# A change to a kernel

A Trainium2 kernel in raw Bass. Each change is traced through the code before it is run; then its result is given, and at the end why.

## The inputs

From the reference program:

~~~python
kernel_name = 'mk_gnn_preln_d4_gnn_r32_41b06c'
~~~

The reference program's inputs, by name, type and shape:

~~~text
x: float32 [3125, 96]
src: int32 [103125]
dst: int32 [103125]
edge_attr_64: float32 [103125, 64]
edge_weight: float32 [103125]
L1_gnn_W_e: float32 [256, 96]
L1_gnn_b_e: float32 [96]
L1_gnn_W_n: float32 [256, 96]
L1_gnn_b_n: float32 [96]
L2_gnn_W1: float32 [96, 96]
L2_gnn_b1: float32 [96]
L2_gnn_W2: float32 [96, 96]
L2_gnn_b2: float32 [96]
L2_gnn_gn1_w: float32 [96]
L2_gnn_gn1_b: float32 [96]
L2_gnn_gn1_a: float32 [96]
L2_gnn_gn2_w: float32 [96]
L2_gnn_gn2_b: float32 [96]
L2_gnn_gn2_a: float32 [96]
L3_gnn_W1: float32 [96, 96]
L3_gnn_b1: float32 [96]
L3_gnn_W2: float32 [96, 96]
L3_gnn_b2: float32 [96]
~~~

## The kernel

This version passes the check below. Parts that the changes do not touch are left out, as marked.

~~~python
# ... lines 1 to 7 stand in the diff
P = 128
N, D, E, DE = 3125, 96, 103125, 64
NT = -(-N // P)
NP = NT * P
LAST = N - (NT - 1) * P
ET = 896
EG = ET // P
WIN = 8
NW = NP // WIN
# ... lines 17 to 23 stand in the diff
ETC = TCLAMP + 16
K_STEPS, ALPHA, BETA = 10, 0.1, 0.9
THETA = BETA ** K_STEPS + ALPHA * sum(BETA ** i for i in range(K_STEPS))
LN_EPS = 1e-5
USCALE = 64.0
RING = 5
EVAC0 = 7
LOSCALE = 2048.0
class Scope:
    def __init__(self, nc, ctx, stage):
        self.nc, self.ctx, self.stage = nc, ctx, stage
    def sb(self, name, shape, dt):
        return self.ctx.enter_context(self.nc.sbuf_tensor(f"{self.stage}_{name}", shape, dt))
    def ps(self, name, shape, dt=F32):
        return self.ctx.enter_context(self.nc.psum_tensor(f"{self.stage}_{name}", shape, dt))
    def sem(self, name):
        return self.ctx.enter_context(self.nc.semaphore(f"{self.stage}_{name}"))
class Chain:
    def __init__(self, eng, sem):
        self.eng, self.sem, self.n = eng, sem, 0
    def __call__(self, ins):
# ... lines 45 to 56 stand in the diff
        rowno = m.sb("rowno", [P, P], F32)
        colno = m.sb("colno", [P, P], F32)
        ident = m.sb("ident", [P, P], F32)
        ones = m.sb("ones", [P, P], F32)
        spread = m.sb("spread", [P, 2, EG, P], F32)
        up = m.sb("up", [P, ET], F32)
        down = m.sb("down", [P, ET], F32)
        low = m.sb("low", [P, QG], F32)
        high = m.sb("high", [P, QG], F32)
        below = m.sb("below", [P, ET], F32)
        touch = m.sb("touch", [P, ET], F32)
        tileI = rowsI[:, :, :].rearrange("p c e -> p (c e)")[:, 0:ETC]
        left = spread[:, 0, :, :].rearrange("p c e -> p (c e)")[:, 0:ETC]
        r1 = m.sb("r1", [P, QG], F32)
        r2 = m.sb("r2", [P, QG], F32)
        bounds = m.sb("bounds", [P, QG, 2], F32)
        boundsI = m.sb("boundsI", [P, QG, 2], I32)
        bc = m.ps("bc", [P, 4, 512])
        s_in = [m.sem(f"edges_loaded{i}") for i in range(4)]
# ... lines 76 to 81 stand in the diff
        block = ctx.enter_context(nc.Block())
        @block.sync
        def _(sp):
            sp.dma_start(rowsI[:, :, :], dst_rows.rearrange("(c p) e -> p c e", p=P)).then_inc(s_in[0], 16)
# ... lines 86 to 94 stand in the diff
                           allow_small_or_imprecise_dtypes=True).then_inc(s_iota, 1)
            nc.gpsimd.iota(rowno[:, :], pattern=[[0, P]], base=0, channel_multiplier=1,
                           allow_small_or_imprecise_dtypes=True).then_inc(s_iota, 1)
            nc.gpsimd.iota(up[:, :], pattern=[[1, ET]], base=1, channel_multiplier=0,
                           allow_small_or_imprecise_dtypes=True).then_inc(s_iota, 1)
            nc.gpsimd.iota(down[:, :], pattern=[[-1, ET]], base=ET, channel_multiplier=0,
                           allow_small_or_imprecise_dtypes=True).then_inc(s_iota, 1)
            nc.gpsimd.iota(low[:, 0:QG - 1], pattern=[[WIN * P, QG - 1]], base=0, channel_multiplier=WIN,
                           allow_small_or_imprecise_dtypes=True).then_inc(s_iota, 1)
            nc.gpsimd.iota(high[:, 0:QG - 1], pattern=[[WIN * P, QG - 1]], base=WIN, channel_multiplier=WIN,
                           allow_small_or_imprecise_dtypes=True).then_inc(s_iota, 1)
            nc.gpsimd.iota(low[:, QG - 1:QG], pattern=[[0, 1]], base=0, channel_multiplier=P,
                           allow_small_or_imprecise_dtypes=True).then_inc(s_iota, 1)
            nc.gpsimd.iota(high[:, QG - 1:QG], pattern=[[0, 1]], base=P, channel_multiplier=P,
                           allow_small_or_imprecise_dtypes=True).then_inc(s_iota, 1)
        @block.tensor
        def _(pe):
            for b in range(2):
                pe.wait_ge(s_diag, b + 1)
                flat = spread[:, b, :, :].rearrange("p c e -> p (c e)")
                for h in range(2):
                    pe.matmul(bc[:, 2 * b + h, 0:ET // 2], ones[:, :], flat[:, h * ET // 2:(h + 1) * ET // 2],
                              start=True, stop=True).then_inc(s_bc, 1)
        @block.vector
        def _(dve):
            do = Chain(dve, s_v)
            dve.wait_ge(s_iota, 8)
            do(nc.vector.tensor_tensor(ident[:, :], rowno[:, :], colno[:, :], ALU.is_equal))
            do(nc.vector.memset(ones[:, :], 1.0))
            dve.wait_ge(s_in[0], 16)
            do(nc.vector.tensor_reduce(least[:, :], rowsI[:, :, :], AX.X, ALU.min))
            nc.vector.tensor_tensor(spread[:, 0, :, :], ident[:, :].unsqueeze(1).to_broadcast([P, EG, P]),
                                    least[:, :].unsqueeze(2).to_broadcast([P, EG, P]), ALU.mult).then_inc(s_diag, 1)
# ... lines 128 to 133 stand in the diff
                    cols = slice(h * ET // 2, (h + 1) * ET // 2)
                    do(nc.vector.tensor_scalar(below[:, cols], bc[:, h, 0:ET // 2], high[:, q:q + 1], None,
                                               ALU.is_lt))
                    do(nc.vector.scalar_tensor_tensor(touch[:, cols], bc[:, 2 + h, 0:ET // 2], low[:, q:q + 1],
                                                      below[:, cols], ALU.is_ge, ALU.mult))
                do(nc.vector.tensor_tensor(below[:, :], touch[:, :], down[:, :], ALU.mult))
                do(nc.vector.tensor_reduce(r1[:, q:q + 1], below[:, :], AX.X, ALU.max))
                do(nc.vector.tensor_tensor(touch[:, :], touch[:, :], up[:, :], ALU.mult))
                do(nc.vector.tensor_reduce(r2[:, q:q + 1], touch[:, :], AX.X, ALU.max))
# ... lines 143 to 150 stand in the diff
            do(nc.vector.tensor_scalar(tileI, srcI[:, :], 7, None, ALU.logical_shift_right))
            do(nc.vector.tensor_scalar(srcI[:, :], srcI[:, :], P - 1, None, ALU.bitwise_and))
            do(nc.vector.scalar_tensor_tensor(key[:, :], dstI[:, :], float(NT), tileI, ALU.mult, ALU.add))
            do(nc.vector.tensor_copy(smod[:, :], srcI[:, :]))
            dve.wait_ge(s_in[3], 16)
            do(nc.vector.tensor_copy(wpart[:, 0, :], weight[:, :]))
            do(nc.vector.tensor_tensor(left, weight[:, :], wpart[:, 0, :], ALU.subtract))
            do(nc.vector.tensor_copy(wpart[:, 1, :], left))
            do(nc.vector.tensor_tensor(left, left, wpart[:, 1, :], ALU.subtract))
            do(nc.vector.tensor_copy(wpart[:, 2, :], left))
def build_matrices(nc, tab_d, key, smod, wpart, CT, indeg, C_d, W_d):
    with ExitStack() as ctx:
        m = Scope(nc, ctx, "build")
        tab = m.sb("tab", [4, NW // 4, 2], I32)
        colsM = m.sb("colsM", [P, WC, CH], F16)
        colsS = m.sb("colsS", [P, P, CH], F16)
        wbase = m.sb("wbase", [P, NW], F32)
        ident = m.sb("ident16", [P, P], F16)
        rowh = m.sb("rowh", [P, P], F16)
        kw = m.sb("kw", [P, 3, CH], F16)
        M = m.sb("M", [P, 3, WC, CH], BF16)
        S = m.sb("S", [P, 3, 4, P, CH], BF16)
# ... lines 173 to 175 left out
        tp = m.ps("tp", [P, 2, 8, P], F16)
        s_const = m.sem("constants_made")
        s_tab = m.sem("table_loaded")
        s_key = m.sem("window_keys")
        s_hot = m.sem("source_onehots")
# ... lines 181 to 187 left out
        s_tp = m.sem("tile_transposed")
# ... lines 189 to 193 left out
        def _(pool):
            small = dict(allow_small_or_imprecise_dtypes=True)
            for k in range(NT):
                nc.gpsimd.iota(colsM[:, k * WIN:(k + 1) * WIN, :], pattern=[[NT, WIN], [0, CH]], base=k,
                               channel_multiplier=0, **small).then_inc(s_const, 1)
# ... lines 199 to 313 left out
def layernorm_relu(nc, do, act_do, x, out, stat, scratch, eps=LN_EPS):
# ... lines 315 to 325 left out
def propagate(nc, x_in, CT, indeg, x_out_d):
    with ExitStack() as ctx:
# ... lines 328 to 340 left out
        acc = m.ps("acc", [P, RING, 512])
# ... lines 342 to 349 left out
        s_acc = m.sem("products_done")
# ... lines 351 to 411 left out
        def _(act):
# ... lines 413 to 417 left out
            def step(nxt, n):
                for k in range(NT + 1):
                    if k < NT:
                        act.wait_ge(s_acc, n + k + 1)
                        nc.scalar.activation(lo[:, k % RING, :], acc[:, k % RING, D:2 * D], ACT.Copy,
                                             scale=1.0 / LOSCALE).then_inc(s_lo, 1)
                        if nxt is not None:
                            act.wait_ge(s_new, n + k + 1)
                            nc.scalar.activation(U[:, nxt, k, 0, :], v[:, k % RING, :], ACT.Copy).then_inc(s_hi, 1)
                    if k >= 1 and nxt is not None:
                        act.wait_ge(s_d, n + k)
                        nc.scalar.activation(U[:, nxt, k - 1, 1, :], d[:, (k - 1) % RING, :], ACT.Copy,
                                             scale=LOSCALE).then_inc(s_u, 1)
# ... lines 431 to 436 left out
        def _(pe):
            pe.sem_inc(s_lo, RING)
            pe.sem_inc(s_s, RING)
            pe.wait_ge(s_one, 1)
            for k in range(NT):
                for t in range(NT):
                    mm = pe.matmul(deg[:, k:k + 1], CT[:, t, k * P:(k + 1) * P], one[:, :],
                                   start=(t == 0), stop=(t == NT - 1))
            mm.then_inc(s_deg, 1)
            def step(cur, n):
                for k in range(NT):
                    pe.wait_ge(s_lo, n + k + 1)
                    pe.wait_ge(s_s, n + k + 1)
                    for t in range(NT):
                        if k == 0:
                            pe.wait_ge(s_u, n + t + 1)
                        mm = pe.matmul(acc[:, k % RING, 0:2 * D], CT[:, t, k * P:(k + 1) * P],
                                       U[:, cur, t, :, :].rearrange("p a f -> p (a f)"),
                                       start=(t == 0), stop=(t == NT - 1))
                    mm.then_inc(s_acc, 1)
            with pe.Fori(0, K_STEPS - 2, 2) as i:
                for b in range(2):
# ... lines 459 to 471 stand in the diff
        Pn = m.sb("Pn", [P, NT, D2], F32)
        Qf = m.sb("Qf", [P, NT, D2], F32)
        tp = m.ps("tp", [P, 2, 512])
        prod = m.ps("prod", [P, 2, 512])
        s_x = m.sem("x_loaded")
        s_w = m.sem("weights_loaded")
        s_c = m.sem("iotas_made")
# ... lines 479 to 483 left out
        s_tp = m.sem("h_turned")
        s_hT = m.sem("turned_h_out")
# ... lines 486 to 491 left out
        def _(sp):
            sp.dma_start(x[:, :, :], x_in.rearrange("(k p) f -> p k f", p=P)).then_inc(s_x, 16)
            for i, (w, b) in enumerate(((We, be), (Wn, bn))):
                sp.dma_start(W[:, 0, i * D:(i + 1) * D], w[0:D, :]).then_inc(s_w, 16)
                sp.dma_start(W[:, 1, i * D:(i + 1) * D], w[D:2 * D, :]).then_inc(s_w, 16)
                sp.dma_start(bias[:, i * D:(i + 1) * D],
                             b.rearrange("(o f) -> o f", o=1).to_broadcast([P, D])).then_inc(s_w, 16)
            sp.wait_ge(s_P, NT)
            sp.dma_start(P_d.rearrange("(k p) f -> p k f", p=P), Pn[:, :, :]).then_inc(s_st, 16)
            sp.wait_ge(s_st, 16)
        @block.gpsimd
        def _(pool):
            nc.gpsimd.iota(colno[:, :], pattern=[[1, P]], base=0, channel_multiplier=0,
                           allow_small_or_imprecise_dtypes=True).then_inc(s_c, 1)
            nc.gpsimd.iota(rowno[:, :], pattern=[[0, P]], base=0, channel_multiplier=1,
                           allow_small_or_imprecise_dtypes=True).then_inc(s_c, 1)
        @block.vector
        def _(dve):
            do = Chain(dve, s_v)
            def root():
                dve.sem_inc(s_var, 1)
                dve.wait_ge(s_root, 1)
            dve.wait_ge(s_c, 2)
            nc.vector.tensor_tensor(ident[:, :], rowno[:, :], colno[:, :], ALU.is_equal).then_inc(s_id, 1)
            dve.wait_ge(s_x, 16)
            layernorm_relu(nc, do, root, x[:, :, :], h[:, :, :], stat, Qf[:, :, 0:D])
            dve.sem_inc(s_h, 1)
            do(nc.vector.tensor_tensor(x[:, :, :], x[:, :, :], h[:, :, :], ALU.add))
            dve.wait_ge(s_w, 96)
            for k in range(NT):
                dve.wait_ge(s_P, k + 1)
                nc.vector.tensor_tensor(Qf[:, k, :], prod[:, k % 2, D2:2 * D2], bias[:, :], ALU.add).then_inc(s_Q, 1)
# ... lines 524 to 530 left out
        def _(act):
            act.wait_ge(s_var, 1)
            nc.scalar.sqrt(stat[:, 2, :], stat[:, 1, :]).then_inc(s_root, 1)
            for k in range(NT):
                act.wait_ge(s_tp, k + 1)
                nc.scalar.activation(hT[:, k % 2, :], tp[0:D, k % 2, 0:P], ACT.Copy).then_inc(s_hT, 1)
                act.wait_ge(s_pr, k + 1)
                nc.scalar.activation(Pn[:, k, :], prod[:, k % 2, 0:D2], ACT.Copy).then_inc(s_P, 1)
        @block.tensor
        def _(pe):
# ... lines 541 to 543 left out
            for k in range(NT + 1):
                if k < NT:
                    if k >= 2:
                        pe.wait_ge(s_hT, k - 1)
                    pe.transpose(tp[0:D, k % 2, 0:P], h[:, k, :], ident[:, :]).then_inc(s_tp, 1)
                if k >= 1:
                    pe.wait_ge(s_hT, k)
                    if k >= 3:
# ... lines 552 to 601 stand in the diff
        s_abs = m.sem("magnitudes_made")
        s_e = m.sem("exponentials_made")
        s_l = m.sem("logarithms_made")
# ... lines 605 to 619 stand in the diff
            sp.dma_start(tab[:, :, :], tab_d[(QG - 1) * P:(QG - 1) * P + NT, :].rearrange("(o q) b -> o q b", o=1)).then_inc(s_tab, 16)
            sp.dma_start(dstI[:, :], dst_cols).then_inc(s_dst, 16)
            sp.dma_start(ew[:, :], w_cols).then_inc(s_ew, 16)
# ... lines 623 to 740 stand in the diff
            do(nc.vector.reciprocal(cnt, cnt))
            do(nc.vector.tensor_tensor(agg[:, :, 0:D], agg[:, :, 0:D], cnt.unsqueeze(2).to_broadcast([P, NT, D]), ALU.mult))
            nc.vector.tensor_tensor(x[:, :, :], x[:, :, :], agg[:, :, 0:D], ALU.add).then_inc(s_fin, 1)
# ... lines 744 to 856 stand in the diff
        C = m.sb("C", [P, NT, NT, P], F16)
        x = m.sb("x", [P, NT, D], F32)
        h = m.sb("h", [P, NT, D], F32)
        cv = m.sb("cv", [P, NT, D], F32)
        U = m.sb("U", [P, NT, 3, D], BF16)
        ident = m.sb("ident", [P, P], F32)
# ... lines 863 to 872 left out
        tp = m.ps("tp", [P, 2, 512])
        acc = m.ps("acc", [P, 4, 512])
# ... lines 875 to 878 left out
        s_c = m.sem("iotas_made")
# ... lines 880 to 885 left out
        s_tp = m.sem("h_turned")
        s_hT = m.sem("turned_h_out")
# ... lines 888 to 892 left out
        s_acc = m.sem("aggregates_done")
# ... lines 894 to 904 left out
        def _(sp):
            sp.dma_start(x[:, :, :], x_in.rearrange("(k p) f -> p k f", p=P)).then_inc(s_x, 16)
# ... lines 907 to 1030 left out
    holder, last, uses, loads = [None] * slots, [None] * slots, [], []
# ... lines 1032 to 1038 left out
        last[s] = u
        uses.append((j, s, not hit))
    return uses, loads
def weighted_gcn(nc, x_in, W_d, wdeg, layers, out):
    RW = 12
    orders = (list(range(NT)), list(range(NT))[::-1])
    uses, loads = stream_plan(orders, RW)
    with ExitStack() as ctx:
# ... lines 1047 to 1050 left out
        V = m.sb("V", [P, NT, D], F32)
        ident = m.sb("ident", [P, P], F32)
        colno = m.sb("colno", [P, P], F32)
        W = m.sb("W", [D, 2, D], F32)
        bias = m.sb("bias", [P, 2, D], F32)
# ... lines 1056 to 1060 left out
        tp = m.ps("tp", [P, 2, 512])
        acc = m.ps("acc", [P, 4, 512])
# ... lines 1063 to 1065 left out
        s_c = m.sem("iotas_made")
# ... lines 1067 to 1070 left out
        s_tp = m.sem("h_turned")
        s_hT = m.sem("turned_h_out")
        s_pr = m.sem("hV_done")
        s_V = m.sem("scaled_made")
        s_acc = m.sem("aggregates_done")
        s_o = m.sem("conv_tiles_made")
        s_exp = m.sem("exponentials_wanted")
        s_e = m.sem("exponentials_made")
# ... lines 1079 to 1102 left out
        def _(dve):
# ... lines 1104 to 1140 left out
            dve.sem_inc(s_exp, 1)
            do(nc.vector.tensor_tensor(x[:, :, :], x[:, :, :], h[:, :, :], ALU.add))
            dve.wait_ge(s_e, 1)
            do(nc.vector.tensor_reduce(tot, V[:, :, :], AX.X, ALU.add))
            dve.sem_inc(s_exp, 1)
            dve.wait_ge(s_e, 2)
            nc.vector.tensor_tensor(x[:, :, :], x[:, :, :], stat[:, 2, :].unsqueeze(2).to_broadcast([P, NT, D]),
                                    ALU.subtract).then_inc(s_fin, 1)
        @block.scalar
        def _(act):
# ... lines 1151 to 1154 left out
            for i in range(NL):
                for k in range(NT):
                    act.wait_ge(s_tp, i * NT + k + 1)
                    nc.scalar.activation(hT[:, k % 2, :], tp[0:D, k % 2, 0:P], ACT.Copy).then_inc(s_hT, 1)
            act.wait_ge(s_exp, 1)
            nc.scalar.activation(V[:, :, :], h[:, :, :], ACT.Exp).then_inc(s_e, 1)
            act.wait_ge(s_exp, 2)
            nc.scalar.activation(stat[:, 2, :], stat[:, 1, :], ACT.Ln).then_inc(s_e, 1)
        @block.tensor
        def _(pe):
            pe.wait_ge(s_par, 16 * 2 * NL)
            seen = {}
            for i in range(NL):
                base = i * NT
                pe.wait_ge(s_h, i + 1)
                for k in range(NT):
                    if k >= 2:
                        pe.wait_ge(s_V, base + k - 1)
                    pe.transpose(tp[0:D, k % 2, 0:P], h[:, k, :], ident[:, :]).then_inc(s_tp, 1)
                    pe.wait_ge(s_hT, base + k + 1)
                    pe.matmul(tp[:, k % 2, P:P + D], hT[:, k % 2, :], W[:, i, :], start=True, stop=True).then_inc(s_pr, 1)
                for n in range(NT):
# ... lines 1177 to 1182 left out
                    for k in range(NT):
                        if n == 0:
                            pe.wait_ge(s_V, base + k + 1)
                        mm = pe.matmul(acc[:, n % 4, 0:D], ring[:, s, k, :], V[:, k, :],
                                       start=(k == 0), stop=(k == NT - 1))
                    mm.then_inc(s_acc, 1)
def gnn(nc, x, src_cols, dst_cols, dst_rows, attr, w_cols, We, be, Wn, bn, W1, b1, W2, b2,
        g1w, g1b, g1a, g2w, g2b, g2a, V1, c1, V2, c2, out):
# ... lines 1191 to 1196 stand in the diff
        o = Scope(nc, outer, "all6")
        indeg = o.sb("indeg", [P, NT * 5], F32)
        CT = o.sb("CT", [P, NT, NP], F16)
        with ExitStack() as ctx:
            m = Scope(nc, ctx, "all7")
# ... lines 1202 to 1214 stand in the diff
           L2_gnn_W1, L2_gnn_b1, L2_gnn_W2, L2_gnn_b2, L2_gnn_gn1_w, L2_gnn_gn1_b, L2_gnn_gn1_a,
           L2_gnn_gn2_w, L2_gnn_gn2_b, L2_gnn_gn2_a, L3_gnn_W1, L3_gnn_b1, L3_gnn_W2, L3_gnn_b2):
    import numpy as np
# ... lines 1218 to 1224 left out
    def columns(a):
        return np.ascontiguousarray(a.reshape(ET, P)[:ETC].T)
    dst_p = padded(dst, ET * P, NO_NODE)
    arrays = {
        "x": padded(x, NP),
# ... lines 1230 to 1249 left out
~~~

## The check

Each version is built for the chip and then run in the instruction-level simulator with its race detector on. The run must end, and the outputs must be finite and agree with the reference within bounds. A version can fail by a data race, a semaphore race, a deadlock, NaN or inf, wrong values, a read of memory that it has not written, or a refusal by the build. The simulator fills memory that was never written with NaN and refuses most reads of bytes that still belong to an earlier tile.

## Change 1, to the kernel above

~~~diff
--- before.py
+++ after.py
@@ -1,7 +1,8 @@
 from contextlib import ExitStack
 import concourse.bass as bass
 from concourse import mybir
-F32, F16, BF16, I32 = mybir.dt.float32, mybir.dt.float16, mybir.dt.bfloat16, mybir.dt.int32
+F32, F16, BF16 = mybir.dt.float32, mybir.dt.float16, mybir.dt.bfloat16
+I32, I16 = mybir.dt.int32, mybir.dt.int16
 ALU = mybir.AluOpType
 ACT = mybir.ActivationFunctionType
 AX = mybir.AxisListType
@@ -17,7 +18,7 @@
 WPT = P // WIN
 WC = WIN * NT
 CH = 4
-ECH = 6
+SE = 6
 NO_NODE = 4000
 QG = 5
 TCLAMP = -(-E // P)
@@ -45,12 +46,13 @@
         self.n += 1
         ins.then_inc(self.sem, 1)
         self.eng.wait_ge(self.sem, self.n)
-def edge_ranges(nc, src_cols, dst_cols, dst_rows, w_cols, tab_d, key, smod, wpart):
+def edge_ranges(nc, src_cols, dst_cols, dst_rows, w_cols, tab_d, row_d, key, smod, wpart):
     with ExitStack() as ctx:
         m = Scope(nc, ctx, "ranges")
         srcI = m.sb("srcI", [P, ETC], I32)
         dstI = m.sb("dstI", [P, ETC], I32)
         rowsI = m.sb("rowsI", [P, EG, P], I32)
+        rows16 = m.sb("rows16", [P, EG, P], I16)
         weight = m.sb("weight", [P, ETC], F32)
         least = m.sb("least", [P, EG], F32)
         most = m.sb("most", [P, EG], F32)
@@ -76,6 +78,7 @@
         s_iota = m.sem("iotas_made")
         s_diag = m.sem("diagonals_made")
         s_bc = m.sem("bounds_broadcast")
+        s_r16 = m.sem("small_targets_made")
         s_bounds = m.sem("bounds_made")
         s_tab = m.sem("bounds_stored")
         s_v = m.sem("ranges_dve_chain")
@@ -86,9 +89,11 @@
             sp.dma_start(srcI[:, :], src_cols).then_inc(s_in[1], 16)
             sp.dma_start(dstI[:, :], dst_cols).then_inc(s_in[2], 16)
             sp.dma_start(weight[:, :], w_cols).then_inc(s_in[3], 16)
+            sp.wait_ge(s_r16, 1)
+            sp.dma_start(row_d.rearrange("o (c p e) -> p (o c) e", p=P, e=P), rows16[:, :, :]).then_inc(s_tab, 16)
             sp.wait_ge(s_bounds, 1)
             sp.dma_start(tab_d.rearrange("(q p) b -> p q b", p=P), boundsI[:, :, :]).then_inc(s_tab, 16)
-            sp.wait_ge(s_tab, 16)
+            sp.wait_ge(s_tab, 32)
         @block.gpsimd
         def _(pool):
             nc.gpsimd.iota(colno[:, :], pattern=[[1, P]], base=0, channel_multiplier=0,
@@ -128,6 +133,8 @@
             do(nc.vector.tensor_reduce(most[:, :], rowsI[:, :, :], AX.X, ALU.max))
             nc.vector.tensor_tensor(spread[:, 1, :, :], ident[:, :].unsqueeze(1).to_broadcast([P, EG, P]),
                                     most[:, :].unsqueeze(2).to_broadcast([P, EG, P]), ALU.mult).then_inc(s_diag, 1)
+            do(nc.vector.tensor_copy(rows16[:, :, :], rowsI[:, :, :]))
+            dve.sem_inc(s_r16, 1)
             dve.wait_ge(s_bc, 4)
             for q in range(QG):
                 for h in range(2):
@@ -143,8 +150,6 @@
             do(nc.vector.tensor_scalar(bounds[:, :, 0], r1[:, :], -1.0, float(ET), ALU.mult, ALU.add))
             do(nc.vector.tensor_scalar(bounds[:, :, 0], bounds[:, :, 0], float(TCLAMP), None, ALU.min))
             do(nc.vector.scalar_tensor_tensor(bounds[:, :, 1], bounds[:, :, 0], 1.0, r2[:, :], ALU.add, ALU.max))
-            do(nc.vector.scalar_tensor_tensor(bounds[:, QG - 1:QG, 1], bounds[:, QG - 1:QG, 0], float(ECH + 1),
-                                              r2[:, QG - 1:QG], ALU.add, ALU.max))
             nc.vector.tensor_copy(boundsI[:, :, :], bounds[:, :, :]).then_inc(s_bounds, 1)
             dve.wait_ge(s_in[1], 16)
             dve.wait_ge(s_in[2], 16)
@@ -459,13 +464,15 @@
                     step(b, i * NT + b * NT)
             step(0, (K_STEPS - 2) * NT)
             step(1, (K_STEPS - 1) * NT)
-def node_terms(nc, x_in, We, be, Wn, bn, P_d, x, Q3, ident, colno):
+def node_terms(nc, x_in, We, be, Wn, bn, P_d, x, Q3):
     D2 = 2 * D
     with ExitStack() as ctx:
         m = Scope(nc, ctx, "terms1")
         h = m.sb("h", [P, NT, D], F32)
         stat = m.sb("stat", [P, 3, NT], F32)
         rowno = m.sb("rowno", [P, P], F32)
+        colno = m.sb("colno", [P, P], F32)
+        ident = m.sb("ident", [P, P], F32)
         W = m.sb("W", [D, 2, D2], F32)
         bias = m.sb("bias", [P, D2], F32)
         hT = m.sb("hT", [D, 2, P], F32)
@@ -552,50 +559,46 @@
                         pe.wait_ge(s_Q, k - 2)
                     pe.matmul(prod[:, (k - 1) % 2, 0:2 * D2], hT[:, (k - 1) % 2, :],
                               W[:, :, :].rearrange("p s f -> p (s f)"), start=True, stop=True).then_inc(s_pr, 1)
-def gated_edges(nc, x_in, src_cols, dst_cols, w_cols, attr, We, be, Wn, bn, tab_d, P_d, x_out_d, wdeg):
+def gated_edges(nc, x_in, src_cols, dst_cols, w_cols, attr, We, be, Wn, bn, tab_d, row_d, P_d, x_out_d, wdeg):
     D2 = 2 * D
     with ExitStack() as ctx:
         m = Scope(nc, ctx, "layer1")
         x = m.sb("x", [P, NT, D], F32)
         Q3 = m.sb("Q3", [P, NT, 3, D2], BF16)
-        ident = m.sb("ident", [P, P], F32)
-        colno = m.sb("colno", [P, P], F32)
+        node_terms(nc, x_in, We, be, Wn, bn, P_d, x, Q3)
         agg = m.sb("agg", [P, NT, D + 2], F32)
-        node_terms(nc, x_in, We, be, Wn, bn, P_d, x, Q3, ident, colno)
-        srcs = m.sb("srcs", [P, 3, 2], I32)
         dstF = m.sb("dstF", [P, ETC], F32)
         dstI = m.sb("dstI", [P, ETC], I32)
         ew = m.sb("ew", [P, ETC], F32)
         tab = m.sb("tab", [1, NT, 2], I32)
-        jbase = m.sb("jbase", [P, NT], F32)
+        nodes = m.sb("nodes", [P, NP], F32)
+        nodeno = m.sb("nodeno", [P, NT], F32)
         Wa = m.sb("Wa", [DE, D2], F32)
-        zero = m.sb("zero", [P, P], BF16)
-        rel = m.sb("rel", [P, ECH], F32)
+        zero = m.sb("zero", [P, P], F32)
         count = m.sb("count", [P, NT], F32)
-        at = m.sb("at", [DE, 3, 2 * P], F32)
-        R = m.sb("R", [P, 3, 2, D2], F32)
-        hot = m.sb("hot", [P, 3, 2, P], F32)
-        hotT = m.sb("hotT", [P, 3, 2, P], BF16)
-        z = m.sb("z", [P, 3, 2, D2], F32)
-        y = m.sb("y", [P, 3, 2, D2], F32)
-        G = m.sb("G", [P, 3, 2, D + 2], F32)
-        zp = m.ps("zp", [P, 3, 512])
-        tp = m.ps("tp", [P, 512])
-        acc = m.ps("acc", [P, 512])
+        srcs = m.sb("srcs", [P, 2, SE], I32)
+        at = m.sb("at", [DE, 2, SE * P], F32)
+        rows = m.sb("rows", [P, 2, SE * P], I16)
+        R = m.sb("R", [P, 2, SE, D2], F32)
+        hot = m.sb("hot", [P, 2, SE, P], F32)
+        hotT = m.sb("hotT", [P, 2, SE, P], BF16)
+        z = m.sb("z", [P, 2, SE, D2], F32)
+        y = m.sb("y", [P, 2, SE, D2], F32)
+        G = m.sb("G", [P, 2, SE, D + 2], F32)
+        zp = [m.ps(f"zp{h}", [P, SE // 2, 512]) for h in range(2)]
+        acc = [m.ps(f"acc{h}", [P, 512]) for h in range(2)]
         s_c = m.sem("constants_made")
         s_tab = m.sem("ranges_loaded")
         s_dst = m.sem("targets_loaded")
         s_w = m.sem("weights_loaded")
         s_ew = m.sem("edge_weights_loaded")
-        s_at = [m.sem(f"attributes_loaded{k}") for k in range(3)]
-        s_ix = [m.sem(f"sources_loaded{k}") for k in range(3)]
-        s_R = [m.sem(f"source_terms_gathered{k}") for k in range(3)]
-        s_gs = m.sem("gathers_begun")
-        s_begun = m.sem("loads_begun")
-        s_rel = m.sem("relative_targets_made")
+        s_at = [m.sem(f"attributes_loaded{h}") for h in range(2)]
+        s_rows = [m.sem(f"target_rows_loaded{h}") for h in range(2)]
+        s_ix = [m.sem(f"sources_loaded{h}") for h in range(2)]
+        s_R = [m.sem(f"source_terms_gathered{h}") for h in range(2)]
+        s_taken = m.sem("waits_taken")
         s_hot = m.sem("onehots_made")
-        s_tp = m.sem("onehots_turned")
-        s_hT = m.sem("turned_onehots_out")
+        s_hT = m.sem("turned_onehots_made")
         s_att = m.sem("attribute_products_done")
         s_z = m.sem("z_summed")
         s_add = m.sem("z_out")
@@ -605,15 +608,15 @@
         s_ms = m.sem("gate_log_and_message_made")
         s_g = m.sem("gates_made")
         s_G = m.sem("gated_messages_made")
-        s_seg = m.sem("pair_aggregated")
-        s_agg = m.sem("node_tile_out")
+        s_seg = m.sem("step_aggregated")
+        s_acc = m.sem("sums_accumulated")
         s_v = m.sem("dve_chain")
         s_st = m.sem("x_stored")
         s_fin = m.sem("x_updated")
         block = ctx.enter_context(nc.Block())
         def ranges(eng, j):
             t0 = eng.value_load(tab[0:1, bass.ds(j, 1), 0:1], min_val=0, max_val=TCLAMP)
-            end = eng.value_load(tab[0:1, bass.ds(j, 1), 1:2], min_val=ECH + 1, max_val=TCLAMP + ECH + 1)
+            end = eng.value_load(tab[0:1, bass.ds(j, 1), 1:2], min_val=1, max_val=TCLAMP + 1)
             return t0, end
         @block.sync
         def _(sp):
@@ -623,118 +626,128 @@
             sp.dma_start(Wa[:, 0:D], We[2 * D:, :]).then_inc(s_w, 16)
             sp.dma_start(Wa[:, D:], Wn[2 * D:, :]).then_inc(s_w, 16)
             sp.wait_ge(s_tab, 16)
-            n = sp.alloc_register("sp_pairs")
+            n = sp.alloc_register("sp_steps")
             sp.reg_mov(n, 0)
-            def chunk(t):
-                c = sp.snap(n)
-                for k in range(3):
-                    sp.wait_ge(s_add, c + k + 1)
-                    sp.sem_inc(s_begun, 1)
-                    sp.dma_start(srcs[:, k, :], src_cols[:, bass.ds(t + 2 * k, 2)]).then_inc(s_ix[k], 16)
-                    sp.wait_ge(s_att, c + k + 1)
-                    sp.dma_start(at[:, k, :], attr[:, bass.ds(t * P + 2 * k * P, 2 * P)]).then_inc(s_at[k], 16)
-                sp.reg_add(n, n, 3)
             with sp.Fori(0, NT) as j:
                 t0, end = ranges(sp, j)
-                with sp.Fori(t0, end, ECH) as t:
-                    chunk(t)
+                with sp.Fori(t0, end, 2 * SE) as t:
+                    p = sp.snap(n)
+                    for h in range(2):
+                        first = t + h * SE
+                        sp.wait_ge(s_hT, p + h + 1)
+                        sp.sem_inc(s_taken, 1)
+                        sp.dma_start(rows[:, h, :], row_d[:, bass.ds(first * P, SE * P)].to_broadcast([P, SE * P])).then_inc(s_rows[h], 16)
+                        sp.wait_ge(s_att, p + h + 1)
+                        sp.sem_inc(s_taken, 1)
+                        sp.dma_start(at[:, h, :], attr[:, bass.ds(first * P, SE * P)]).then_inc(s_at[h], 16)
+                        sp.wait_ge(s_add, p + h + 1)
+                        sp.sem_inc(s_taken, 1)
+                        sp.dma_start(srcs[:, h, :], src_cols[:, bass.ds(first, SE)]).then_inc(s_ix[h], 16)
+                    sp.reg_add(n, n, 2)
             sp.wait_ge(s_fin, 1)
             sp.dma_start(x_out_d.rearrange("(k p) f -> p k f", p=P), x[:, :, :]).then_inc(s_st, 16)
             sp.wait_ge(s_st, 16)
         @block.gpsimd
         def _(pool):
-            nc.gpsimd.iota(jbase[:, :], pattern=[[P, NT]], base=0, channel_multiplier=0,
+            nc.gpsimd.iota(nodes[:, :], pattern=[[1, NP]], base=0, channel_multiplier=0,
                            allow_small_or_imprecise_dtypes=True).then_inc(s_c, 1)
-            nc.gpsimd.memset(zero[:, :], 0.0).then_inc(s_c, 1)
-            nc.gpsimd.memset(G[:, :, :, D + 1:D + 2], 1.0).then_inc(s_c, 1)
+            nc.gpsimd.iota(nodeno[:, :], pattern=[[P, NT]], base=0, channel_multiplier=1,
+                           allow_small_or_imprecise_dtypes=True).then_inc(s_c, 1)
             pool.wait_ge(s_tab, 16)
-            n = pool.alloc_register("pool_chunks")
-            pool.reg_mov(n, 0)
+            loads = pool.alloc_register("pool_loads")
+            pool.reg_mov(loads, 0)
             with pool.Fori(0, NT) as j:
                 t0, end = ranges(pool, j)
-                with pool.Fori(t0, end, ECH):
-                    pool.reg_add(n, n, 16)
-                    c = pool.snap(n)
-                    for k in range(3):
-                        pool.wait_ge(s_ix[k], c)
-                        pool.sem_inc(s_gs, 1)
-                        for u in range(2):
+                with pool.Fori(t0, end, 2 * SE):
+                    pool.reg_add(loads, loads, 16)
+                    loaded = pool.snap(loads)
+                    for h in range(2):
+                        pool.wait_ge(s_ix[h], loaded)
+                        pool.sem_inc(s_taken, 1)
+                        for u in range(SE):
                             nc.gpsimd.indirect_dma_start(
-                                R[:, k, u, :], None, P_d,
-                                bass.IndirectOffsetOnAxis(ap=srcs[:, k, u:u + 1], axis=0)).then_inc(s_R[k], 16)
+                                R[:, h, u, :], None, P_d,
+                                bass.IndirectOffsetOnAxis(ap=srcs[:, h, u:u + 1], axis=0)).then_inc(s_R[h], 16)
         @block.vector
         def _(dve):
             do = Chain(dve, s_v)
-            dve.wait_ge(s_c, 3)
+            nc.vector.memset(zero[:, :], 0.0).then_inc(s_c, 1)
+            nc.vector.memset(agg[:, :, :], 0.0).then_inc(s_c, 1)
+            nc.vector.memset(z[:, 1, :, :], 0.0).then_inc(s_c, 1)
+            nc.vector.memset(y[:, 1, :, :], 0.0).then_inc(s_c, 1)
+            nc.vector.memset(hot[:, 1, :, :], 0.0).then_inc(s_c, 1)
+            nc.vector.memset(G[:, :, :, :], 0.0).then_inc(s_c, 1)
+            dve.wait_ge(s_c, 8)
+            nc.vector.memset(G[:, :, :, D + 1:D + 2], 1.0).then_inc(s_c, 1)
             dve.wait_ge(s_dst, 16)
             do(nc.vector.tensor_copy(dstF[:, :], dstI[:, :]))
+            dve.wait_ge(s_c, 9)
             dve.wait_ge(s_ew, 16)
             dve.wait_ge(s_tab, 16)
-            n = dve.alloc_register("dve_pairs")
+            n = dve.alloc_register("dve_steps")
             dve.reg_mov(n, 0)
+            loads = dve.alloc_register("dve_loads")
+            dve.reg_mov(loads, 0)
             gathered = dve.alloc_register("dve_gathered")
             dve.reg_mov(gathered, 0)
-            def relative(t, j, c):
-                dve.wait_ge(s_hot, c + 1)
-                nc.vector.tensor_scalar(rel[:, :], dstF[:, bass.ds(t, ECH)], jbase[:, bass.ds(j, 1)], None,
-                                        ALU.subtract).then_inc(s_rel, 3)
-                dve.wait_ge(s_rel, c + 3)
-            def onehots(k, t, p):
-                dve.wait_ge(s_seg, p + 1)
-                nc.vector.tensor_copy(G[:, k, :, D:D + 1], ew[:, bass.ds(t + 2 * k, 2)].unsqueeze(2))
-                nc.vector.tensor_tensor(hot[:, k, :, :], colno[:, :].unsqueeze(1).to_broadcast([P, 2, P]),
-                                        rel[:, 2 * k:2 * k + 2].unsqueeze(2).to_broadcast([P, 2, P]),
+            last = dve.alloc_register("dve_last_node_tile")
+            dve.reg_mov(last, 0)
+            def turned(h, j, loaded):
+                dve.wait_ge(s_rows[h], loaded)
+                nc.vector.tensor_scalar(hotT[:, h, :, :].rearrange("p u e -> p (u e)"), rows[:, h, :],
+                                        nodeno[:, bass.ds(j, 1)], None, ALU.is_equal).then_inc(s_hT, 1)
+            def onehots(h, t, j):
+                nc.vector.tensor_copy(G[:, h, :, D:D + 1], ew[:, bass.ds(t + h * SE, SE)].unsqueeze(2))
+                nc.vector.tensor_tensor(hot[:, h, :, :],
+                                        nodes[:, bass.ds(j * P, P)].unsqueeze(1).to_broadcast([P, SE, P]),
+                                        dstF[:, bass.ds(t + h * SE, SE)].unsqueeze(2).to_broadcast([P, SE, P]),
                                         ALU.is_equal).then_inc(s_hot, 1)
-            def add(k, p, c):
+            def add(h, p, arrived):
                 dve.wait_ge(s_z, p + 1)
-                dve.wait_ge(s_R[k], c)
-                nc.vector.tensor_tensor(z[:, k, :, :], zp[:, k, 0:2 * D2].rearrange("p (u f) -> p u f", u=2),
-                                        R[:, k, :, :], ALU.add).then_inc(s_add, 1)
-            def logs(k, p):
-                dve.wait_ge(s_l, p + 1)
-                nc.vector.scalar_tensor_tensor(z[:, k, :, 0:D], z[:, k, :, 0:D], 0.0, y[:, k, :, 0:D],
-                                               ALU.min, ALU.subtract)
-                nc.vector.scalar_tensor_tensor(z[:, k, :, D:], z[:, k, :, D:], 0.0, y[:, k, :, D:],
-                                               ALU.max, ALU.add).then_inc(s_ms, 1)
-            def gated(k, p):
-                dve.wait_ge(s_g, p + 1)
-                nc.vector.tensor_tensor(G[:, k, :, 0:D], y[:, k, :, 0:D], z[:, k, :, D:],
+                dve.wait_ge(s_R[h], arrived)
+                nc.vector.tensor_tensor(z[:, h, :, :].rearrange("p (b u) f -> p b (u f)", b=SE // 2),
+                                        zp[h][:, :, 0:2 * D2],
+                                        R[:, h, :, :].rearrange("p (b u) f -> p b (u f)", b=SE // 2),
+                                        ALU.add).then_inc(s_add, 1)
+            def logs(h, p):
+                dve.wait_ge(s_l, p + 2)
+                nc.vector.scalar_tensor_tensor(z[:, h, :, D:], z[:, h, :, D:], 0.0, y[:, h, :, D:],
+                                               ALU.max, ALU.add)
+                nc.vector.scalar_tensor_tensor(z[:, h, :, 0:D], z[:, h, :, 0:D], 0.0, y[:, h, :, 0:D],
+                                               ALU.min, ALU.subtract).then_inc(s_ms, 1)
+            def gated(h, p):
+                dve.wait_ge(s_g, p + 2)
+                nc.vector.tensor_tensor(G[:, h, :, 0:D], y[:, h, :, 0:D], z[:, h, :, D:],
                                         ALU.mult).then_inc(s_G, 1)
+            def accumulate(h, p, j):
+                dve.wait_ge(s_seg, p + 3)
+                into = agg[:, bass.ds(j, 1), :]
+                nc.vector.tensor_tensor(into, into, acc[h][:, 0:D + 2].unsqueeze(1), ALU.add).then_inc(s_acc, 1)
             with dve.Fori(0, NT) as j:
                 t0, end = ranges(dve, j)
-                a = dve.snap(n)
-                dve.reg_add(gathered, gathered, 32)
-                now = dve.snap(gathered)
-                relative(t0, j, a)
-                for k in range(3):
-                    onehots(k, t0, a + k)
-                    if k >= 1:
-                        add(k - 1, a + (k - 1), now)
-                    if k >= 2:
-                        logs(k - 2, a + (k - 2))
-                        gated(k - 2, a + (k - 2))
-                with dve.Fori(t0 + ECH, end, ECH) as t:
-                    c = dve.snap(n) + 3
-                    before = dve.snap(gathered)
-                    dve.reg_add(gathered, gathered, 32)
-                    now = dve.snap(gathered)
-                    relative(t, j, c)
-                    for k in range(3):
-                        onehots(k, t, c + k)
-                        add((k + 2) % 3, c + (k - 1), before if k == 0 else now)
-                        logs((k + 1) % 3, c + (k - 2))
-                        gated((k + 1) % 3, c + (k - 2))
-                    dve.reg_add(n, n, 3)
-                b = dve.snap(n) + 3
-                add(2, b - 1, dve.snap(gathered))
-                logs(1, b - 2)
-                gated(1, b - 2)
-                logs(2, b - 1)
-                gated(2, b - 1)
-                dve.wait_ge(s_seg, b + 3)
-                nc.vector.tensor_copy(agg[:, bass.ds(j, 1), :], acc[:, 0:D + 2].unsqueeze(1)).then_inc(s_agg, 1)
-                dve.reg_add(n, n, 3)
-            dve.wait_ge(s_agg, NT + 1)
+                with dve.Fori(t0, end, 2 * SE) as t:
+                    p = dve.snap(n)
+                    before = nc.s_assert_within(dve.snap(last), 0, NT - 1,
+                                                skip_runtime_bounds_check_because="zero or a past j of the loop")
+                    dve.reg_add(loads, loads, 16)
+                    loaded = dve.snap(loads)
+                    dve.reg_add(gathered, gathered, 16 * SE)
+                    arrived = dve.snap(gathered)
+                    for h in range(2):
+                        turned(h, j, loaded)
+                        accumulate(h, p + (h - 2), before)
+                        onehots(h, t, j)
+                        logs(1 - h, p + (h - 1))
+                        add(h, p + h, arrived)
+                        gated(1 - h, p + (h - 1))
+                    dve.reg_mov(last, j)
+                    dve.reg_add(n, n, 2)
+            end = dve.snap(n)
+            logs(1, end - 1)
+            gated(1, end - 1)
+            accumulate(0, end - 2, NT - 1)
+            accumulate(1, end - 1, NT - 1)
+            dve.wait_ge(s_acc, end + 3)
             cnt = count[:, :]
             do(nc.vector.tensor_copy(wdeg[:, :], agg[:, :, D]))
             do(nc.vector.tensor_scalar(cnt, agg[:, :, D + 1], 1.0, None, ALU.max))
@@ -744,113 +757,78 @@
         @block.scalar
         def _(act):
             act.preload_act_table_set("natural_log_exp_and_others")
+            act.sem_inc(s_l, 1)
+            act.wait_ge(s_c, 9)
             act.wait_ge(s_tab, 16)
-            n = act.alloc_register("act_pairs")
+            n = act.alloc_register("act_steps")
             act.reg_mov(n, 0)
-            def turned(k, p):
-                act.wait_ge(s_tp, p + 1)
-                nc.scalar.activation(hotT[:, k, :, :], tp[:, 0:2 * P].rearrange("p (u e) -> p u e", u=2),
-                                     ACT.Copy).then_inc(s_hT, 1)
-            def magnitude(k, p):
-                act.wait_ge(s_add, p + 1 + 3)
-                nc.scalar.activation(y[:, k, :, :], z[:, k, :, :], ACT.Abs).then_inc(s_abs, 1)
-            def gates(k, p):
-                act.wait_ge(s_ms, p + 1)
-                nc.scalar.activation(y[:, k, :, 0:D], z[:, k, :, 0:D], ACT.Exp).then_inc(s_g, 1)
-            def softplus(k, p):
+            def gates(h, p):
+                act.wait_ge(s_ms, p + 2)
+                nc.scalar.activation(y[:, h, :, 0:D], z[:, h, :, 0:D], ACT.Exp).then_inc(s_g, 1)
+            def softplus(h, p):
+                act.wait_ge(s_add, p + 3)
+                nc.scalar.activation(y[:, h, :, :], z[:, h, :, :], ACT.Abs).then_inc(s_abs, 1)
                 act.wait_ge(s_abs, p + 1)
-                nc.scalar.activation(y[:, k, :, :], y[:, k, :, :], ACT.Exp, scale=-1.0).then_inc(s_e, 1)
+                nc.scalar.activation(y[:, h, :, :], y[:, h, :, :], ACT.Exp, scale=-1.0).then_inc(s_e, 1)
                 act.wait_ge(s_e, p + 1)
-                nc.scalar.activation(y[:, k, :, :], y[:, k, :, :], ACT.Ln, bias=1.0).then_inc(s_l, 1)
+                nc.scalar.activation(y[:, h, :, :], y[:, h, :, :], ACT.Ln, bias=1.0).then_inc(s_l, 1)
             with act.Fori(0, NT) as j:
                 t0, end = ranges(act, j)
-                a = act.snap(n)
-                for k in range(3):
-                    turned(k, a + k)
-                    if k >= 1:
-                        magnitude(k - 1, a + (k - 1))
-                    if k >= 2:
-                        gates(k - 2, a + (k - 2))
-                    if k >= 1:
-                        softplus(k - 1, a + (k - 1))
-                with act.Fori(t0 + ECH, end, ECH):
-                    c = act.snap(n) + 3
-                    for k in range(3):
-                        turned(k, c + k)
-                        magnitude((k + 2) % 3, c + (k - 1))
-                        gates((k + 1) % 3, c + (k - 2))
-                        softplus((k + 2) % 3, c + (k - 1))
-                    act.reg_add(n, n, 3)
-                b = act.snap(n) + 3
-                magnitude(2, b - 1)
-                gates(1, b - 2)
-                softplus(2, b - 1)
-                gates(2, b - 1)
-                act.reg_add(n, n, 3)
+                with act.Fori(t0, end, 2 * SE):
+                    p = act.snap(n)
+                    for h in range(2):
+                        gates(1 - h, p + (h - 1))
+                        softplus(h, p + h)
+                    act.reg_add(n, n, 2)
+            gates(1, act.snap(n) - 1)
         @block.tensor
         def _(pe):
-            pe.sem_inc(s_add, 3)
-            pe.sem_inc(s_att, 3)
-            pe.sem_inc(s_seg, 3)
-            pe.sem_inc(s_hT, 1)
-            pe.sem_inc(s_hot, 1)
-            pe.sem_inc(s_agg, 1)
-            pe.wait_ge(s_c, 3)
+            pe.sem_inc(s_add, 2)
+            pe.sem_inc(s_att, 2)
+            pe.sem_inc(s_hT, 2)
+            pe.sem_inc(s_acc, 1)
+            pe.wait_ge(s_c, 9)
             pe.wait_ge(s_w, 32)
             pe.wait_ge(s_tab, 16)
-            n = pe.alloc_register("pe_pairs")
+            pe.matmul(acc[0][:, 0:D + 2], zero[:, :], zero[:, 0:D + 2], start=True, stop=True).then_inc(s_seg, 1)
+            n = pe.alloc_register("pe_steps")
             pe.reg_mov(n, 0)
             loads = pe.alloc_register("pe_loads")
             pe.reg_mov(loads, 0)
-            def sums(k, p, c, j):
-                pe.wait_ge(s_hot, p + 2)
-                pe.wait_ge(s_hT, p + 1)
-                for u in range(2):
-                    mm = pe.transpose(tp[:, u * P:(u + 1) * P], hot[:, k, u, :], ident[:, :])
-                mm.then_inc(s_tp, 1)
+            def sums(h, p, loaded, j):
                 pe.wait_ge(s_add, p + 1)
-                pe.wait_ge(s_at[k], c)
-                for u in range(2):
-                    mm = pe.matmul(zp[:, k, u * D2:(u + 1) * D2], at[:, k, u * P:(u + 1) * P], Wa[:, :],
-                                   start=(u == 0), stop=False, skip_group_check=True)
+                pe.wait_ge(s_at[h], loaded)
+                for u in range(SE):
+                    mm = pe.matmul(zp[h][:, u // 2, u % 2 * D2:(u % 2 + 1) * D2], at[:, h, u * P:(u + 1) * P],
+                                   Wa[:, :], start=(u % 2 == 0), stop=False, skip_group_check=True)
                 mm.then_inc(s_att, 1)
-                pe.wait_ge(s_hT, p + 2)
-                for u in range(2):
+                pe.wait_ge(s_hT, p + 3)
+                for u in range(SE):
                     for part in range(3):
-                        mm = pe.matmul(zp[:, k, u * D2:(u + 1) * D2], hotT[:, k, u, :],
+                        mm = pe.matmul(zp[h][:, u // 2, u % 2 * D2:(u % 2 + 1) * D2], hotT[:, h, u, :],
                                        Q3[:, bass.ds(j, 1), part, :].rearrange("p o f -> p (o f)"),
                                        start=False, stop=(part == 2), skip_group_check=True)
                 mm.then_inc(s_z, 1)
-            def aggregate(k, p):
-                pe.wait_ge(s_G, p + 1)
-                for u in range(2):
-                    mm = pe.matmul(acc[:, 0:D + 2], hot[:, k, u, :], G[:, k, u, :],
-                                   start=False, stop=(u == 1), skip_group_check=True)
+            def aggregate(h, p):
+                pe.wait_ge(s_hot, p + 2)
+                pe.wait_ge(s_acc, p + 2)
+                pe.wait_ge(s_G, p + 2)
+                for u in range(SE):
+                    mm = pe.matmul(acc[h][:, 0:D + 2], hot[:, h, u, :], G[:, h, u, :],
+                                   start=(u == 0), stop=(u == SE - 1))
                 mm.then_inc(s_seg, 1)
+            pe.sem_inc(s_hot, 1)
             with pe.Fori(0, NT) as j:
                 t0, end = ranges(pe, j)
-                pe.wait_ge(s_agg, j + 1)
-                pe.matmul(acc[:, 0:D + 2], zero[:, :], zero[:, 0:D + 2], start=True, stop=False,
-                          skip_group_check=True)
-                a = pe.snap(n)
-                pe.reg_add(loads, loads, 16)
-                l0 = pe.snap(loads)
-                for k in range(3):
-                    sums(k, a + k, l0, j)
-                    if k >= 2:
-                        aggregate(k - 2, a + (k - 2))
-                with pe.Fori(t0 + ECH, end, ECH):
-                    c = pe.snap(n) + 3
+                with pe.Fori(t0, end, 2 * SE):
+                    p = pe.snap(n)
                     pe.reg_add(loads, loads, 16)
-                    lc = pe.snap(loads)
-                    for k in range(3):
-                        sums(k, c + k, lc, j)
-                        aggregate((k + 1) % 3, c + (k - 2))
-                    pe.reg_add(n, n, 3)
-                b = pe.snap(n) + 3
-                aggregate(1, b - 2)
-                aggregate(2, b - 1)
-                pe.reg_add(n, n, 3)
+                    loaded = pe.snap(loads)
+                    for h in range(2):
+                        sums(h, p + h, loaded, j)
+                        aggregate(1 - h, p + (h - 1))
+                    pe.reg_add(n, n, 2)
+            aggregate(1, pe.snap(n) - 1)
 def residual_gcn(nc, x_in, C_d, layers, x_out_d):
     with ExitStack() as ctx:
         m = Scope(nc, ctx, "layer2")
@@ -1191,6 +1169,7 @@
     tab_d = nc.dram_tensor("range_table", [QG * P, 2], I32, kind="Internal").ap()
     C_d = nc.dram_tensor("C_blocks", [NT, P, NP], F16, kind="Internal").ap()
     W_d = nc.dram_tensor("W_blocks", [NT, P, NP], F32, kind="Internal").ap()
+    row_d = nc.dram_tensor("target_rows", [1, ET * P], I16, kind="Internal").ap()
     P_d = nc.dram_tensor("source_terms", [NP, 2 * D], F32, kind="Internal").ap()
     x1_d, x2_d, x3_d = (nc.dram_tensor(f"x_after_{i}", [NP, D], F32, kind="Internal").ap() for i in range(3))
     with ExitStack() as outer:
@@ -1202,13 +1181,13 @@
             key = m.sb("key", [P, ETC], F32)
             smod = m.sb("smod", [P, ETC], F16)
             wpart = m.sb("wpart", [P, 3, ETC], BF16)
-            edge_ranges(nc, src_cols, dst_cols, dst_rows, w_cols, tab_d, key, smod, wpart)
+            edge_ranges(nc, src_cols, dst_cols, dst_rows, w_cols, tab_d, row_d, key, smod, wpart)
             build_matrices(nc, tab_d, key, smod, wpart, CT, indeg, C_d, W_d)
         propagate(nc, x, CT, indeg, x1_d)
     with ExitStack() as outer:
         o = Scope(nc, outer, "all8")
         wdeg = o.sb("wdeg", [P, NT], F32)
-        gated_edges(nc, x1_d, src_cols, dst_cols, w_cols, attr, We, be, Wn, bn, tab_d, P_d, x2_d, wdeg)
+        gated_edges(nc, x1_d, src_cols, dst_cols, w_cols, attr, We, be, Wn, bn, tab_d, row_d, P_d, x2_d, wdeg)
         residual_gcn(nc, x2_d, C_d, ((W1, b1, g1w, g1b, g1a), (W2, b2, g2w, g2b, g2a)), x3_d)
         weighted_gcn(nc, x3_d, W_d, wdeg, ((V1, c1), (V2, c2)), out)
 def kernel(x, src, dst, edge_attr_64, edge_weight, L1_gnn_W_e, L1_gnn_b_e, L1_gnn_W_n, L1_gnn_b_n,
~~~

### Trace

1. The hunks in order.
 - Header: adds I16; `ECH = 6` becomes `SE = 6`.
 - `edge_ranges`: adds `rows16` (I16), semaphore s_r16, a DMA of rows16 into `row_d` with s_tab +16, and a final wait of 32; removes the extra clamp on bounds of column QG-1.
 - `node_terms`: ident and colno become local; Q3 and x are still passed in.
 - `gated_edges`: new buffers with two halves of SE=6 tiles; zp is two tensors of 3 banks, acc two tensors of 1 bank; tp is gone.
 - All engine loops are rewritten with skewed semaphores (s_hT, s_acc, s_seg, s_l).
 - `gnn`: adds `row_d` [1, ET*P] I16 and passes it on.

2. PSUM. zp0 takes 3 banks, zp1 3, acc0 1, acc1 1: 8 in all, the whole of PSUM. node_terms used 4 banks in its own stack, which ended. It fits.

3. SBUF. NT = 25, NP = 3200, TCLAMP = ceil(103125/128) = 806, ETC = 822. Bytes per partition: x 9600; Q3 25*3*192*2 = 28800; agg 25*98*4 = 9800; dstF, dstI, ew 3288 each = 9864; tab 200; nodes 12800; nodeno 100; Wa 768; zero 512; count 100; srcs 48; at 2*768*4 = 6144; rows 3072; R 2*6*192*4 = 9216; hot 6144; hotT 3072; z 9216; y 9216; G 2*6*98*4 = 4704; wdeg 100. The sum is about 123 500, well below 208 KiB. In the ranges stage, rows16 adds 7*128*2 = 1792 bytes. Existing there: srcI, dstI, weight 9864; rowsI 3584; rowno, colno, ident, ones 2048; spread 7168; up, down, below, touch 14336; from outside, CT 160000, indeg 500, key 3288, smod 1644, wpart 4932; small rest. It fits.

4. Reads past the arrays. t0 is at most 806, and the loop steps 12 from t0 while t < end. end is at most 807, from max(t0+1, r2). The largest t is 806 and then t+12 = 818, which is at most 822. Without the clamp, t = 806 happens only at t0 = 806. `bass.ds(first, SE)` with first = t+6 reaches 818. In the builder's range, t may reach max 806 and first + SE = 818 ≤ 822. attr and row_d have 896*128 columns, so 818*128 is inside.

5. Does removing the clamp break another reader of the table? build_matrices uses rows 0 to NW - 1 for windows (NW = 400 rows); the QG-1 rows served gated_edges. bounds[:, :, 1] covers every column by the line that stays, so end ≥ t0+1. Each inner loop runs at least once. r2 is the last touching tile + 1. An edge outside the tile range gives hot = 0, as dstF is global and is compared with nodes.

6. rows16. The copy from int32 to int16 passes through fp32; values reach at most NO_NODE 4000 or 3124, which is exact. `do(...)` waits for completion, then `dve.sem_inc(s_r16, 1)`. The DMA uses `row_d.rearrange("o (c p e) -> p (o c) e")`, where tile row c*128+p holds e of tile c*P+p. ET = 896 = 7*128, matching `dst_rows.rearrange("(c p) e -> p c e")`. Flat index (c*128+p)*128+e equals tile*128+e. Is s_tab used with two increasers in flight? The only wait is 32, the full total. The first DMA does not gate anything else. This closes.
 The rows16 copy is placed after the second spread op, with s_v ordering through Chain. The most read before it is behind its own `do`.

7. Sync loads: `sp.wait_ge(s_hT, p + h + 1)`. s_hT starts at 2 from PE, then +1 per turned. At step q = p+h, the wait needs q+1 = 2+(q-1) turned ops, that is steps 0 to q-2 done. rows[h] was last read by turned q-2. Closed. s_att is the same, with at[h] read by step q-2. s_add: add q-2 done, but srcs[h] is read by the gathers of q-2; add q-2 waited for their R. Closed.
 `s_taken` is incremented after each wait and never waited on. The increment follows a wait, a sequencing marker as s_begun was in the passing version.

8. Are the several initial increments by PE ordered against other engines' increments? s_hT gets +2 from PE and then increments from DVE. `turned(0)` can happen only after rows are loaded, and that load waited on s_hT ≥ 1. With PE's sem_inc 2, the value 1 is reached only by PE; for h=1, wait 2 could be met by DVE's +1 with PE's 2, but PE's is atomic and DVE's follows it. s_add and s_att: the wait by SP of ≥1 needs PE's 2. DVE's add waits s_z, set by PE after its incs. s_acc: PE +1; DVE's first accumulate waits s_seg ≥ p-2+3 = 1, given by PE's zero matmul after the incs. s_hot: `pe.sem_inc(s_hot, 1)` comes at the end of PE's prologue, while DVE's onehots(0) may increment s_hot first. Can onehots run before it? onehots(0) follows accumulate(0, -2), which waits s_seg ≥ 1 set by the zero matmul. The matmul's completion may precede PE's sem_inc. Then s_hot could be DVE's 1, then PE's 1. Who waits on s_hot? Only PE: `pe.wait_ge(s_hot, p + 2)` with p = -1 in aggregate(1,-1), needing 1, after its own inc. That wait for 1 is met by PE's own inc or by DVE's. For q = 0 it waits for 2, which needs both. Wait 1 is met whatever DVE does, and hot[1] is read there, prepared by the memset. The two increments are both before or unordered with a wait≥1 that either can meet; but PE's is in program order before it, so the wait adds nothing that DVE's could falsely supply. A later DVE increment running past the wait is normal pipelining.

9. s_l: act.sem_inc(s_l, 1), then logs(1, -1) waits s_l ≥ 1; logs(h, p) waits p+2, meaning Ln of steps 0..p done. It is met first by ACT itself. s_ms: logs(-1) gives 1; gates(1,-1) waits 1. s_g after it is 1; gated(1,-1) waits 1. s_G: 1; aggregate(1,-1) waits 1. s_seg: zero matmul 1, aggregate -1 gives 2. accumulate(1,-1) waits s_seg ≥ 2. At DVE step h=1, p=0 that read is acc[1] of aggregate -1. Consistent.
 s_acc: aggregate(h,p) waits s_acc ≥ p+2, where s_acc starts 1 and accumulate(-2) makes 2. aggregate(-1) waits 1, aggregate(0) waits 2: accumulate(-2), which read acc[0], is done. aggregate(q) needs accumulate(q-2). Correct.

10. Deadlock walk, DVE step q: turned(q), accumulate(q-2) [needs aggregate q-2], onehots(q), logs(q-1), add(q), gated(q-1). PE step q: attribute matmuls (s_add ≥ q+1: add q-2), s_hT ≥ q+3 (turned q), z; then aggregate(q-1): s_hot ≥ q+1 (onehots q-1), s_acc ≥ q+1 (accumulate q-3), s_G ≥ q+1 (gated q-1). ACT step q: gates(q-1) needs logs q-1; softplus(q) needs s_add ≥ q+3 (add q). logs(q-1) needs softplus q-1, which needs add q-1. accumulate(q-2) needs aggregate q-2, which needs gated q-2, issued in DVE step q-1. No cycle. Tail: logs(end-1), gates, gated, aggregate, accumulates with s_seg ≥ end+1 and end+2; s_seg total is 1+1+end. s_acc ≥ end+3: 1 + (end+2). Met.

11. Hazards between PE and DVE on hot[h]: onehots(q) overwrites hot read by aggregate q-2; accumulate(q-2) waited s_seg ≥ q+1, which covers it. G[h]'s D column likewise. hotT[h]: turned(q) overwrites hotT read by the z matmuls of q-2. Guard? turned waits only rows loaded; DVE's own add(q-2) waited s_z ≥ q-1 earlier. Closed. zp[h]: PE waits add q-2.
 z[h]: add(q) writes z[h] read by gates q-2 (ACT) and gated q-2 (DVE). gated(q-2) waited s_g ≥ q, covering gates. y[h]: Abs(q) writes y[h] read by gated q-2; ACT waits only for s_add of q, and add(q) comes after gated(q-2) in DVE's queue, but is completion ordered? DVE is strict FIFO, and a later completion follows. PE increments s_add only at its start, by 2. Abs reads z from add.

12. Same-engine RAW and WAW on DVE. logs(q-1) writes the z D: half and then the 0:D half; gated(q-1) waits s_g, which follows s_ms on the second; FIFO completion covers the first, whose read by gated follows. G D-column writes have no increment of their own but precede onehots' increment. agg: accumulate(q) reads and writes agg[j], after accumulate(q-1) wrote agg of often the same j, only `.then_inc(s_acc, 1)`. Is there a wait on it on DVE? None directly, but PE aggregate(q) waits s_acc ≥ q+2, meaning accumulate q-2, whereas accumulate(q) depends on aggregate(q), so q-2 is ordered. For accumulate(q-1) → accumulate(q): in between DVE ran onehots, logs, add, gated and turned, and waited on s_z, s_l, s_g, s_seg. Do these imply accumulate(q-1) completed? After accumulate(q-1) in step q+1, onehots(q+1), logs(q), then gated(q) waits s_g, set by gates(q) after logs(q)'s s_ms. logs(q) completed after accumulate(q-1) in a FIFO engine. The tail has accumulate(0, end-2) and accumulate(1, end-1) back to back: end-1 waits s_seg ≥ end+2, from aggregate(end-1), needing s_acc ≥ end+1, only accumulate end-3. gated(end-1) precedes both. So accumulate(end-2) writes `agg[:, NT-1, :]` and accumulate(end-1) reads the same bytes.

13. Does anything order that pair? The wait between them is `dve.wait_ge(s_seg, p + 3)`, whose source does not follow accumulate(end-2). The Trainium skill's VectorE page states that DRAIN does not make a same-engine read-after-write safe without a semaphore. The passing code, however, has same-engine pairs too: old `logs` then `gated` via semaphores, and `rel` with its own wait. All RAW pairs there were waited. Before the new loop, memset G then memset column also waits s_c. So the design waits on every RAW, and this tail pair alone has none.

14. Are the two the same bytes? Both take j = NT-1 = 24, columns 0:98, all partitions: the first writes, the second reads `into`. aggregate(end-1) can be complete before accumulate(end-2) finishes: both were released by gated(end-1), and accumulate(end-2) itself waits only for the older s_seg. The unordered overlap is therefore visible to a race detector on every schedule.

15. Other items. Gather R[h]: the gathers of q wait for s_ix, after add q-2; safe. The final reads of agg wait s_acc ≥ end+3. `before` for q-2 at h=0 and h=1 is the tile of the previous trip; in the very first trip it is 0, adding zeros. acc[1] before: aggregate -1 uses zeroed G. s_c sums: 2 iotas + 6 memsets = 8, then 9. No other opening.

16. Forecast: the tail pair `accumulate(0, end - 2, NT - 1)` then `accumulate(1, end - 1, NT - 1)` reads and writes agg with no ordering wait between them, which should be reported as a data race. The unordered s_hot increments rank below it, since PE's own increment already satisfies the first wait.

Verdict before the run: it fails with a data race (chance of passing: 25 in 100).

### Result

The version failed with a data race.

~~~text
RaceCondition: Single-core race (core 0)
READ(layer1_agg) without proper synchronization with prior op WRITE(layer1_agg) which is DVE instruction #4447, but this READ is only synchronized with DVE instructions through #4446.
Prior Instruction I-6957 : DVE TensorTensor wait:S[layer1_step_aggregated]>=R[DVE_tmp_6949] out=[dt.float32@layer1_agg_set+2352:[[2450, 128], [1, 98]]] in=[dt.float32@layer1_agg_set+2352:[[2450, 128], [1, 98]], dt.float32@layer1_acc0_set:[[512, 128], [1, 98]]] op=AluOpType.add  update:S[layer1_sums_accumulated]++1
Current Instruction I-6961 : DVE TensorTensor wait:S[layer1_step_aggregated]>=R[DVE_tmp_6958] out=[dt.float32@layer1_agg_set+2352:[[2450, 128], [1, 98]]] in=[dt.float32@layer1_agg_set+2352:[[2450, 128], [1, 98]], dt.float32@layer1_acc1_set:[[512, 128], [1, 98]]] op=AluOpType.add  update:S[layer1_sums_accumulated]++1
~~~

## Trying a fix

Steps 12 to 14 found it: DVE #4447, I-6957 in the message, is `accumulate(0, end - 2, NT - 1)`, and I-6961 is `accumulate(1, end - 1, NT - 1)`, synchronized only through #4446; offset +2352 is 24*98, tile 24. A wait on s_acc must separate them: 1 + (end + 1) = end + 2.

~~~diff
--- before.py
+++ after.py
@@ -747,4 +747,5 @@
             gated(1, end - 1)
             accumulate(0, end - 2, NT - 1)
+            dve.wait_ge(s_acc, end + 2)
             accumulate(1, end - 1, NT - 1)
             dve.wait_ge(s_acc, end + 3)
~~~

The wait needs PE's opening increment and the end + 1 accumulates of steps -2 to end - 2, all issued before it, so it ends and orders the write of agg before the second read. Inside the loop each pair is already separated by a gated step that waits for `s_g`. The tail divisions and the two later layers ran in no failing run, so a value fault could still show there; that risk is small. Chance of passing: 88 in 100.

The patched version passed the check.

The run confirms that the added wait ends the race and that nothing later fails the check; the patched version was not run on a chip. It cures the fault with the order the data needs. "A wait on s_acc must separate them" is too strong: issuing the first sum before `logs(1, end - 1)` would let the `s_g` wait cover it. No other printed place needs mending.

## Why change 1 failed

The rule behind the message: a DVE read needs a wait or an explicit drain that covers the earlier DVE write, even on one engine. Before the change, `agg` was written once per node tile by a `tensor_copy` from `acc`, so no sum was read back into another.

The Trainium skill's VectorE page says a same-engine read-after-write without a semaphore was measured stale. Whether it bites here depends on how long the `s_seg` wait lasts, so harm on a chip is possible.

The trace in hindsight. The forecast was right. Step 12 decided it by following the `s_acc` counts to the tail; steps 13 and 14 tied it to the same bytes. Step 15 says "aggregate -1 uses zeroed G", which is false: column D + 1 of G is already 1.0, because PE waits for `s_c` at 9. The product is zero because `hot[:, 1, :, :]` was cleared. Step 5 on `build_matrices` rested partly on left-out lines. The `s_hot` ordering that step 8 closed was not reported, and the patched version passed with it unchanged.

To carry over. When a software-pipelined loop gets a new epilogue with two read-modify-write sums into the same buffer, check that an explicit drain stands between the two, or a wait that covers the first sum's completion, through its own increment or through that of a later compute instruction on the same engine, since instructions that ordered the pair inside the loop may not stand between them in the tail.
